# A change to a kernel

A Trainium2 kernel in raw Bass. Each change is traced through the code before it is run; then its result is given, and at the end why.

## The inputs

From the reference program:

~~~python
kernel_name = 'mk_flamingo_gated_d1_seqx_r8_808dc8'
~~~

The reference program's inputs, by name, type and shape:

~~~text
x: float32 [2, 512, 128]
ctx_1024: float32 [2, 32, 128]
g_xattn: float32 [1]
g_ffn: float32 [1]
L0_xattn_Wq: float32 [128, 128]
L0_xattn_bq: float32 [128]
L0_xattn_Wk: float32 [128, 128]
L0_xattn_bk: float32 [128]
L0_xattn_Wv: float32 [128, 128]
L0_xattn_bv: float32 [128]
L0_xattn_Wo: float32 [128, 128]
L0_ffn_Wg: float32 [8, 128]
L0_ffn_W1: float32 [8, 128, 512]
L0_ffn_b1: float32 [8, 512]
L0_ffn_W2: float32 [8, 512, 128]
L0_ffn_b2: float32 [8, 128]
~~~

## The kernel

This version passes the check below. Parts that the changes do not touch are left out, as marked.

~~~python
from contextlib import ExitStack
import concourse.bass as bass
from concourse import mybir
ALU = mybir.AluOpType
ACT = mybir.ActivationFunctionType
AX = mybir.AxisListType
F32 = mybir.dt.float32
F16 = mybir.dt.float16
I32 = mybir.dt.int32
U32 = mybir.dt.uint32
BF16 = mybir.dt.bfloat16
LN_EPS = 1e-5
K_SCALE = 16.0
P_LOG_SCALE = 5.545177444479562
O_SCALE = 16.0
WO_SCALE = 16.0
W_SCALE = 256.0
H_SCALE = 16.0
B2_SCALE = 256.0
def gated_block(nc, x, ctx_in, g_xattn, g_ffn, Wq, bq, Wk, bk, Wv, bv, Wo, Wg, W1, b1, W2, b2, out):
    B, N, D = x.shape
    M = ctx_in.shape[1]
    H = 16
    HD = D // H
    E, _, I = W1.shape
    P = 128
    T = N // P
    G = H * M // P
    HG = H // G
    C = I // P
    VC = HG * HD + HG
    BIAS_ROWS = 33
    MAX_ROWS = 32 + H
# ... lines 34 to 37 left out
    W1_HI, W1_LO, W2_HI, W2_LO, B2_AT, B1_AT = 0, I, 2 * I, 3 * I, 4 * I, 4 * I + D
    WR = B1_AT + 2 * C
    B2_ROWS = 33
    assert (B, N, D, M, E, I) == (2, 512, 128, 32, 8, 512)
    R_WG, R_B1, R_ALL = 0, E, E + E * C
    C_SMALL = 2 * D
    assert NB * P >= N * K2 and SPARE == 7
    with ExitStack() as stack:
        def sb(name, shape, dt):
            return stack.enter_context(nc.sbuf_tensor(name, shape, dt))
        def sem(name):
            return stack.enter_context(nc.semaphore(name))
        bank = [stack.enter_context(nc.psum_tensor(f"bank{i}", [P, 512], F32)) for i in range(8)]
        ones = sb("ones", [P, P], F32)
# ... lines 52 to 55 left out
        group_mask = sb("group_mask", [P, G, HG], F32)
        neg_sel = sb("neg_sel", [MAX_ROWS, G, HG, M], BF16)
        expert_no = sb("expert_no", [P, E], F32)
        ident_h = sb("ident_h", [P, P], F16)
        before = sb("before", [P, P], F16)
# ... lines 61 to 66 left out
        x_sb = sb("x_sb", [P, B, T, D], F32)
# ... lines 68 to 73 left out
        g_row = sb("g_row", [1, 2], F32)
        b2_sb = sb("b2_sb", [B2_ROWS, E, D], F32)
        wkT = sb("wkT", [P, D], F32)
        turned = sb("turned", [P, C_SMALL + R_ALL], F32)
        wvT, woT, smallT = turned[:, 0:D], turned[:, D:2 * D], turned[:, C_SMALL:C_SMALL + R_ALL]
        ctxT = sb("ctxT", [P, B * M], F32)
        ctxT4 = sb("ctxT4", [P, B, HG, M], F32)
# ... lines 81 to 85 left out
        wo32 = sb("wo32", [P, D], F32)
        wo_hi = sb("wo_hi", [P, D], F16)
# ... lines 88 to 93 left out
        v32 = sb("v32", [P, B, D], F32)
        vr = sb("vr", [P, B, G, VC], F16)
        v_lo = sb("v_lo", [P, B, G, HG * HD], F16)
# ... lines 97 to 101 left out
        xln = sb("xln", [P, B, T, D], F32)
# ... lines 103 to 107 left out
        p32 = sb("p32", [P, B, G, N], F32)
        p_hi = sb("p_hi", [P, B, G, N], F16)
# ... lines 110 to 137 left out
        raw1 = sb("raw1", [P, E, I], F32)
        raw2 = sb("raw2", [P, E, C * D], F32)
        wall = sb("wall", [P, E * WR // 2], U32)
        spare_raw = sb("spare_raw", [P, SPARE * WR // 2], U32)
        wall_e = wall[:, :].bitcast(F16).rearrange("p (e w) -> p e w", e=E)
        spare_w = spare_raw[:, :].bitcast(F16).rearrange("p (j w) -> p j w", j=SPARE)
        unit = sb("unit", [P, B * D], F32)
        z_rows = sb("z_rows", [P, B, NB, 2 * D], F16)
        zTb = raw1[:, :, :].rearrange("p e i -> p (e i)").bitcast(F16)[:, 0:NBLK * 2 * P].rearrange(
            "p (n h t) -> p n h t", n=NBLK, h=2)
        h32 = [p32[:, 0, i, :].rearrange("p (c t) -> p c t", c=C) for i in range(3)]
        h_hl = p32[:, 1, 0:3, :].rearrange("p g n -> p (g n)").bitcast(F16).rearrange(
            "p (h i c t) -> p h i c t", h=2, i=3, c=C)
        h_hi, h_lo = h_hl[:, 0], h_hl[:, 1]
        taken = [p_hi[:, b].rearrange("p g n -> p (g n)").bitcast(F32).rearrange("p (t k d) -> p t k d", t=T, k=K2)
                 for b in range(B)]
# ... lines 154 to 159 stand in the diff
        ld_ctx, ld_wk, ld_wvo, ld_small, ld_wq, ld_bk, ld_bq, ld_bv, ld_g, ld_b2 = (
            sem(n) for n in ("ld_ctx", "ld_wk", "ld_wvo", "ld_small", "ld_wq", "ld_bk", "ld_bq", "ld_bv", "ld_g",
                             "ld_b2"))
        ld_w = [sem(f"ld_w{e}") for e in range(E)]
        stored = sem("stored")
        pool_step, w_step, max_consts, neg_sel_done, group_mask_done, route_consts, zeros_done, b2_cleared = (
            sem(n) for n in ("pool_step", "w_step", "max_consts", "neg_sel_done", "group_mask_done", "route_consts",
# ... lines 167 to 174 stand in the diff
            sem(n) for n in ("kbd_done", "kq_ps", "bias_row_ps", "bias_col_ps"))
        kq_hi_done, kq_lo_done, bias_hi_done, bias_lo_done, bias_col_done, v_done = (
            sem(n) for n in ("kq_hi_done", "kq_lo_done", "bias_hi_done", "bias_lo_done", "bias_col_done",
                             "v_done"))
        v32_done, v_step, sums_done = sem("v32_done"), sem("v_step"), sem("sums_done")
        wo32_done, wo_hi_done, wo_lo_done = sem("wo32_done"), sem("wo_hi_done"), sem("wo_lo_done")
        dve_step = sem("dve_step")
        xln_done, xT_ps, x_hi_done, x_lo_done = (sem(n) for n in ("xln_done", "xT_ps", "x_hi_done", "x_lo_done"))
# ... lines 183 to 190 stand in the diff
        logits_ps, pick_done, gap_done, th_done, rank_ps, slot_done, spare_done = (
            sem(n) for n in ("logits_ps", "pick_done", "gap_done", "th_done", "rank_ps", "slot_done", "spare_done"))
        b2_hi_done, b2_done, b1_done = sem("b2_hi_done"), sem("b2_done"), sem("b1_done")
        cleared = [sem(f"cleared{b}") for b in range(B)]
        scattered = [sem(f"scattered{b}") for b in range(B)]
        z_loaded = [[sem(f"z_loaded{b}_{i}") for i in range(3)] for b in range(B)]
        spare_loaded = [sem(f"spare_loaded{j}") for j in range(SPARE)]
        kept = [sem(f"kept{b}") for b in range(B)]
        gathered = [[sem(f"gathered{b}_{t}") for t in range(T)] for b in range(B)]
        w_hi_act, w_split = sem("w_hi_act"), sem("w_split")
        turn_ps, turn_done, up_ps, gelu_done, hi_done, lo_done, down_ps, o_kept = (
            sem(n) for n in ("turn_ps", "turn_done", "up_ps", "gelu_done", "hi_done", "lo_done", "down_ps", "o_kept"))
        out_done = sem("out_done")
        tok = x.rearrange("b (p t) d -> p b t d", t=T)
        out_tok = out.rearrange("b (p t) d -> p b t d", t=T)
        wkT_bank = bank[3][:, 0:D]
        turned_bank = bank[5][:, 0:C_SMALL + R_ALL]
        ctxT_bank = bank[1][:, 0:B * M]
        bq33_bank = bank[6][:, 0:BIAS_ROWS]
        kT_bank = bank[2][:, 0:B * M]
        g_bank = bank[5][:, C_SMALL + R_ALL:C_SMALL + R_ALL + 2]
# ... lines 212 to 218 stand in the diff
        maxT_bank = [bank[5], bank[7]]
        half_bank = [bank[0], bank[1]]
        route_bank = bank[6]
        up_bank = [bank[2], bank[3], bank[7]]
        turn_bank = [bank[4], bank[0]]
        down_bank = [bank[5], bank[1]]
        Z_LOADS = [(0, 4), (4, 8), (8, NB)]
        STORES = [(0, 4), (4, 8), (8, 12), (12, NB)]
# ... lines 227 to 232 stand in the diff
        def _(sp):
            sp.dma_start(wk_sb[:, :], Wk).then_inc(ld_wk, 16)
            sp.dma_start(x_sb[:, 0], tok[:, 0]).then_inc(ld_x[0], 16)
            sp.dma_start(qkv_rows[:, 1, :], bk.rearrange("(a d) -> a d", a=1)).then_inc(ld_bk, 16)
            sp.dma_start(wq_sb[:, :], Wq).then_inc(ld_wq, 16)
            sp.dma_start(qkv_rows[:, 0, :], bq.rearrange("(a d) -> a d", a=1)).then_inc(ld_bq, 16)
            sp.dma_start(x_sb[:, 1], tok[:, 1]).then_inc(ld_x[1], 16)
# ... lines 240 to 242 left out
            sp.dma_start(smalls[R_B1:R_B1 + E * C, :], b1.rearrange("e (c i) -> (e c) i", i=P)).then_inc(ld_small, 16)
            sp.dma_start(g_row[0:1, 0:1], g_xattn.rearrange("(a d) -> a d", a=1)).then_inc(ld_g, 16)
            sp.dma_start(g_row[0:1, 1:2], g_ffn.rearrange("(a d) -> a d", a=1)).then_inc(ld_g, 16)
            sp.dma_start(qkv_rows[:, 2, :], bv.rearrange("(a d) -> a d", a=1)).then_inc(ld_bv, 16)
            for e in range(E):
                sp.dma_start(raw1[:, e, :], W1[e]).then_inc(ld_w[e], 16)
                sp.dma_start(raw2[:, e, :].rearrange("p (c d) -> p c d", c=C),
                             W2[e].rearrange("(c p) d -> p c d", p=P)).then_inc(ld_w[e], 16)
# ... lines 251 to 296 left out
        def _(pool):
            gp = nc.gpsimd
            gp.memset(ones[:, :], 1.0).then_inc(pool_step, 1)
            pool.wait_ge(pool_step, 1)
            gp.affine_select(out=ident[:, :], in_=ones[:, :], pattern=[[-1, P]], compare_op=ALU.is_equal, fill=0.0,
                             base=0, channel_multiplier=1).then_inc(ident_done, 1)
            gp.memset(sel33[:, :], 0.0).then_inc(pool_step, 1)
            gp.memset(head_mask[:, :], K_SCALE * HD ** -0.5).then_inc(pool_step, 1)
            gp.memset(neg_half[:, :], -0.5).then_inc(pool_step, 1)
            pool.wait_ge(pool_step, 4)
            for r in (0, 32):
                gp.memset(sel33[:, r:r + 1], 1.0).then_inc(sel33_done, 1)
            gp.affine_select(out=head_mask[:, :], in_=head_mask[:, :], pattern=[[-HD, H]], compare_op=ALU.is_ge,
                             fill=0.0, base=0, channel_multiplier=1).then_inc(pool_step, 1)
            pool.wait_ge(pool_step, 5)
            gp.affine_select(out=head_mask[:, :], in_=head_mask[:, :], pattern=[[HD, H]], compare_op=ALU.is_ge,
                             fill=0.0, base=HD - 1, channel_multiplier=-1).then_inc(head_mask_done, 1)
            gp.memset(ones33[:, :], 1.0).then_inc(ones33_done, 1)
            gp.memset(group_mask[:, :, :], 1.0).then_inc(pool_step, 1)
# ... lines 316 to 343 stand in the diff
                             base=0, channel_multiplier=-1).then_inc(route_consts, 1)
            gp.memset(ones_h[:, :], 1.0).then_inc(route_consts, 1)
            gp.memset(pick[:, :, :, :, :], 0.0).then_inc(route_consts, 1)
            gp.iota(expert_no[:, :], [[1, E]], base=0, channel_multiplier=0,
                    allow_small_or_imprecise_dtypes=True).then_inc(route_consts, 1)
            gp.iota(spare_end[:, :, :], [[P, SPARE], [-P, E - 1]], base=P * (E - 2), channel_multiplier=0,
                    allow_small_or_imprecise_dtypes=True).then_inc(route_consts, 1)
            for k in range(4):
                gp.memset(fills[:, :, k], P * (k + 1.0) if k < 3 else -1.0).then_inc(route_consts, 1)
# ... lines 353 to 400 stand in the diff
                pool.wait_ge(slot_done, b + 1)
                for t in range(T):
                    for k in range(K2):
                        gp.indirect_dma_start(
                            sent[b], bass.IndirectOffsetOnAxis(ap=slot[:, b, t, k:k + 1], axis=0),
                            rows[:, b, t, :], None).then_inc(scattered[b], 16)
# ... lines 407 to 419 left out
        def _(act):
            ac = nc.scalar
# ... lines 422 to 428 left out
            def weights_high(e, *which):
                act.wait_ge(ld_w[e], 32)
                for n in which or range(2):
                    raw, hi = ((raw1, W1_HI), (raw2, W2_HI))[n]
                    ac.activation(wall_e[:, e, hi:hi + I], raw[:, e, :], ACT.Copy, scale=W_SCALE).then_inc(w_hi_act, 1)
            def kq_high(b):
                high_half(kq_hi[:, b, :], kq_bank[b][:, :], kq_ps, b + 1, kq_hi_done)
            def bias_high(b):
                high_half(bias33[:, b, :], bias_row_bank[b][0:BIAS_ROWS, :], bias_row_ps, b + 1, bias_hi_done)
            def bias_columns(b):
                act.wait_ge(bias_col_ps, b + 1)
                ac.activation(bias_col[:, b, :], bias_col_bank[b][:, 0:G], ACT.Copy, bias=P_LOG_SCALE,
                              scale=1.0 / K_SCALE).then_inc(bias_col_done, 1)
            def max_rows(b):
                act.wait_ge(maxT_ps, b + 1)
                ac.copy(maxT[:, b, :], maxT_bank[b][0:MAX_ROWS, 0:N // 2].bitcast(BF16)).then_inc(maxT_done, 1)
            def exponentials(b, g):
                act.wait_ge(scoresT_ps, b * G + g + 1)
                ac.activation(p32[:, b, g, :], scoresT_bank[g % 2][:, :], ACT.Exp, bias=bias_col[:, b, g:g + 1],
                              scale=1.0 / K_SCALE).then_inc(exp_done, 1)
            def p_high(b, g):
                act.wait_ge(exp_done, b * G + g + 1)
                ac.copy(p_hi[:, b, g, :], p32[:, b, g, :]).then_inc(p_hi_done, 1)
# ... lines 452 to 467 left out
            def gelus(n):
# ... lines 469 to 472 left out
                for c in range(C):
                    if j < E:
                        bias = smallT[:, R_B1 + j * C + c:R_B1 + j * C + c + 1]
                    else:
                        bias = spare_w[:, j - E, B1_AT + 2 * c:B1_AT + 2 * c + 2].bitcast(F32)
                        act.wait_ge(spare_loaded[j - E], 16 * (b + 1))
                    ac.activation(h32[n % 3][:, c, :], up_bank[n % 3][:, c * P:(c + 1) * P], ACT.Gelu, bias=bias,
                                  scale=1.0 / W_SCALE).then_inc(gelu_done, 1)
            act.wait_ge(wkT_ps, 1)
            ac.copy(wkT[:, :], wkT_bank).then_inc(wkT_done, 1)
            act.wait_ge(ctxT_ps, 1)
            ac.copy(ctxT[:, :], ctxT_bank).then_inc(ctxT_done, 1)
            act.wait_ge(bq33_ps, 1)
            ac.copy(bq33[:, :], bq33_bank).then_inc(bq33_done, 1)
# ... lines 487 to 530 stand in the diff
            for g in range(G):
                exponentials(1, g)
# ... lines 533 to 540 stand in the diff
            z_whole(1)
            keep_turned(0)
            gelus(0)
            keep_turned(1)
            gelus(1)
            for n in range(2, NBLK):
# ... lines 547 to 552 left out
        @block.tensor
        def _(pe):
            te = nc.tensor
            def product(out_, a_hi, a_lo, b_hi, b_lo, start=True, stop=True):
                te.matmul(out_, a_hi, b_hi, start=start, stop=False, skip_group_check=True)
                te.matmul(out_, a_hi, b_lo, start=False, stop=False, skip_group_check=True)
# ... lines 559 to 564 stand in the diff
            def keys(b):
                pe.wait_ge(kbd_done, b + 1)
                te.matmul(kq_bank[b][:, :], wq_sb[:, :], k_bd[:, b].rearrange("p h m -> p (h m)"), start=True,
                          stop=True).then_inc(kq_ps, 1)
            def bias_row(b):
                te.matmul(bias_row_bank[b][0:BIAS_ROWS, :], bq33[:, :], k_bd[:, b].rearrange("p h m -> p (h m)"),
                          start=True, stop=True).then_inc(bias_row_ps, 1)
            def scores(b, *tiles):
                for t in tiles:
                    if t == 0:
                        pe.wait_ge(x_hi_done, b + 1)
                        pe.wait_ge(x_lo_done, b + 1)
                        pe.wait_ge(kq_hi_done, b + 1)
                        pe.wait_ge(kq_lo_done, b + 1)
                    n = b * T + t
                    if n >= 2:
                        pe.wait_ge(max_done, n - 1)
                    rows = slice(t * P, (t + 1) * P)
                    product(scores_bank[n % 2][:, :], x_hi[:, b, rows], x_lo[:, b, rows], kq_hi[:, b, :],
                            kq_lo[:, b, :], stop=False)
                    if t == 0:
                        pe.wait_ge(bias_lo_done, b + 1)
                    te.matmul(scores_bank[n % 2][:, :], ones33[:, :], bias33[:, b, :], start=False, stop=True,
                              skip_group_check=True).then_inc(scores_ps, 1)
            def bias_columns(b):
                pe.wait_ge(bias_lo_done, b + 1)
                for g in range(G):
                    t_ = te.matmul(bias_col_bank[b][:, g:g + 1], bias33[:, b, g * P:(g + 1) * P], ones33[:, 0:1],
                                   start=True, stop=True)
                t_.then_inc(bias_col_ps, 1)
            def transpose_max(b):
                pe.wait_ge(max_split, b + 1)
                pe.wait_ge(bias_col_done, b + 1)
                for t in range(T):
                    t_ = te.transpose(maxT_bank[b][0:MAX_ROWS, t * P // 2:(t + 1) * P // 2].bitcast(BF16),
                                      max_hl[:, b, t, :], ident_b[:, :])
                t_.then_inc(maxT_ps, 1)
            def begin_transposed(b, g):
                n = b * G + g
                if n >= 2:
                    pe.wait_ge(exp_done, n - 1)
# ... lines 606 to 608 left out
            def less_maxima(b, g):
                pe.wait_ge(maxT_done, b + 1)
                pe.wait_ge(neg_sel_done, 1)
                te.matmul(scoresT_bank[(b * G + g) % 2][:, :], neg_sel[:, g].rearrange("p h m -> p (h m)"),
                          maxT[:, b, :], start=False, stop=True, skip_group_check=True).then_inc(scoresT_ps, 1)
            def scores_transposed(b, *groups):
                for g in groups:
# ... lines 616 to 622 stand in the diff
                    pe.wait_ge(p_lo_done, 2 * G)
                    pe.wait_ge(zT_done, 2)
                for half in range(2):
                    for u in range(2):
                        t = 2 * half + u
                        rows = slice(t * P, (t + 1) * P)
                        for g in range(G):
                            at = (u * G + g) * VC
                            first = u == 0 and g == 0
                            last = u == 1 and g == G - 1
                            full = half_bank[half][:, at:at + VC]
# ... lines 634 to 665 left out
            def ranks(b):
                pe.wait_ge(route_consts, 14)
                pe.wait_ge(pick_done, b + 1)
                at = B * T * E + b * (T + 1) * E
# ... lines 670 to 678 left out
            def turn(m):
# ... lines 680 to 684 left out
                for i, n in enumerate(TURNS[m]):
# ... lines 686 to 689 left out
                    for h in range(2):
                        at = (2 * i + h) * P // 2
# ... lines 692 to 714 left out
            def down(n):
# ... lines 716 to 720 left out
                if b == 0 and j < E:
                    pe.wait_ge(w_split, 2 * j + 2)
                w = weights_of(n)
                out_ = down_bank[n % 2][:, 0:D]
                te.matmul(out_, b2_rows[:, :], w[:, B2_AT:B2_AT + D], start=True, stop=False, skip_group_check=True)
                pe.wait_ge(lo_done, n + 1)
                for c in range(C):
                    t_ = product(out_, h_hi[:, n % 3, c, :], h_lo[:, n % 3, c, :],
# ... lines 729 to 739 stand in the diff
            pe.wait_ge(ld_bk, 16)
            te.matmul(kT_bank, qkv_rows[:, 1, :], ones[0:1, 0:B * M], start=False, stop=True).then_inc(kT_ps, 1)
# ... lines 742 to 780 stand in the diff
            scores(1, 1, 2)
            pe.wait_ge(v_done, 1)
            pe.wait_ge(sums_done, 1)
            values(0)
            bias_columns(1)
            scores(1, 3)
# ... lines 787 to 817 left out
        def _(dve):
# ... lines 819 to 834 left out
            def normalise(dst, src, b, value, done):
                dve.wait_ge(rstd_done, value)
                for t in range(T):
                    i_ = ve.tensor_scalar(dst[:, b, t, :], src[:, b, t, :], moments[:, b, t, 0:1],
                                          rstd[:, b, t:t + 1], ALU.subtract, ALU.mult)
                    if t % 2 == 1:
                        i_.then_inc(done, 1)
# ... lines 842 to 847 left out
            def x_low(b):
                low_half(x_lo[:, b, :], xT_bank[b][:, :], x_hi[:, b, :], x_hi_done, b + 1).then_inc(x_lo_done, 1)
            def keys_low(b):
                low_half(kq_lo[:, b, :], kq_bank[b][:, :], kq_hi[:, b, :], kq_hi_done, b + 1).then_inc(kq_lo_done, 1)
            def bias_low(b):
                low_half(bias33[32:33, b, :], bias_row_bank[b][32:33, :], bias33[32:33, b, :], bias_hi_done,
                         b + 1).then_inc(bias_lo_done, 1)
            def maxima(b, *tiles):
                for t in tiles:
                    n = b * T + t
                    dve.wait_ge(scores_ps, n + 1)
                    ve.tensor_reduce(maxes[:, b, t, :], scores_bank[n % 2][:, :].rearrange("p (h m) -> p h m", h=H),
                                     AX.X, ALU.max).then_inc(max_done, 1)
            def split_maxima(b):
                dve.wait_ge(max_done, T * (b + 1))
                link(ve.tensor_copy(max_hl[:, b, :, 0:H], maxes[:, b, :, :]))
                ve.tensor_tensor(max_hl[:, b, :, 32:32 + H], maxes[:, b, :, :], max_hl[:, b, :, 0:H],
                                 ALU.subtract).then_inc(max_split, 1)
            def wo_low():
                dve.wait_ge(wo_hi_done, 1)
                ve.scalar_tensor_tensor(out=wo_lo[:, :], in0=wo32[:, :], scalar=WO_SCALE, in1=wo_hi[:, :],
                                        op0=ALU.mult, op1=ALU.subtract).then_inc(wo_lo_done, 1)
            def b2_low():
                dve.wait_ge(b2_hi_done, 1)
                at = wall_e[32:33, :, B2_AT:B2_AT + D]
                ve.scalar_tensor_tensor(out=at, in0=b2_sb[32:33, :, :], scalar=B2_SCALE, in1=at, op0=ALU.mult,
                                        op1=ALU.subtract).then_inc(b2_done, 1)
            def gate_constants():
                dve.wait_ge(tanh_done, 1)
# ... lines 877 to 883 stand in the diff
                dve.wait_ge(pv_ps, 2 * b + half + 1)
                sums = half_bank[half][:, 0:2 * G * VC].rearrange("p (u c) -> p u c", c=VC)
                r_ = r_den[:, b, 2 * half:2 * half + 2].rearrange("p t g h -> p (t g) h")
                link(ve.reciprocal(r_, sums[:, :, HG * HD:VC]))
                ve.tensor_tensor(
                    o32[:, b, 2 * half:2 * half + 2, :].rearrange("p t (g h d) -> p (t g) h d", g=G, h=HG),
                    sums[:, :, 0:HG * HD].rearrange("p u (h d) -> p u h d", h=HG),
                    r_.unsqueeze(3).to_broadcast([P, 2 * G, HG, HD]), ALU.mult).then_inc(o_done, 1)
# ... lines 892 to 912 left out
            def choose(b):
                dve.wait_ge(route_consts, 14)
                dve.wait_ge(logits_ps, b + 1)
                at = b * T * E
                link(ve.tensor_copy(logits[:, b].rearrange("p t e -> p (t e)"), route_bank[:, at:at + T * E]))
                for t in range(T):
                    i_ = ve.max(top8[:, b, t, :], logits[:, b, t, :])
                link(i_)
                for t in range(T):
                    i_ = ve.max_index(top8_at[:, b, t, :], top8[:, b, t, :], logits[:, b, t, :])
                link(i_)
                wide = [P, T, K2, E]
                ve.tensor_tensor(pick[:, b, 0:T, :, :],
                                 expert_no[:, :].unsqueeze(1).unsqueeze(1).to_broadcast(wide),
                                 top8_at[:, b, :, 0:K2].unsqueeze(3).to_broadcast(wide),
                                 ALU.is_equal).then_inc(pick_done, 1)
                ve.tensor_tensor(gap[:, b, :], top8[:, b, :, 0], top8[:, b, :, 1], ALU.subtract).then_inc(gap_done, 1)
            def locate(b):
                dve.wait_ge(pick_done, b + 1)
                dve.wait_ge(rank_ps, b + 1)
                at = B * T * E + b * (T + 1) * E
                rank = route_bank[:, at:at + T * E].rearrange("p (t e) -> p t e", t=T)
                total = route_bank[:, at + T * E:at + (T + 1) * E]
                link(ve.tensor_tensor(fuller[:, :, :], total.unsqueeze(2).to_broadcast([P, E, 4]), fills[:, :, :],
                                      ALU.is_gt))
                link(ve.tensor_tensor(spare_cnt[:, :, :, :].rearrange("p e f k -> p e (f k)"),
                                      fuller[:, :, :].rearrange("p e k -> p (e k)").unsqueeze(1).to_broadcast(
                                          [P, E, E * 4]),
                                      spare_of[:, :, :, :].rearrange("p e f k -> p e (f k)"), ALU.mult))
                link(ve.tensor_reduce(spare_at[:, b, :], spare_cnt[:, :, :, :].rearrange("p e f k -> p e (f k)"),
                                      AX.X, ALU.add))
                link(ve.scalar_tensor_tensor(out=moved[:, :, :], in0=rank, scalar=float(P),
                                             in1=spare_at[:, b, :].unsqueeze(1).to_broadcast([P, T, E]),
                                             op0=ALU.is_ge, op1=ALU.mult))
                link(ve.tensor_tensor(place[:, :, :], moved[:, :, :], rank, ALU.add))
                link(ve.tensor_tensor(picked[:, :, :, :], pick[:, b, 0:T, :, :],
                                      place[:, :, :].unsqueeze(2).to_broadcast([P, T, K2, E]), ALU.mult))
                link(ve.tensor_reduce(inside[:, :, :], picked[:, :, :, :], AX.X, ALU.add))
                ve.scalar_tensor_tensor(out=slot[:, b], in0=top8_at[:, b, :, 0:K2], scalar=float(P),
                                        in1=inside[:, :, :], op0=ALU.mult, op1=ALU.add).then_inc(slot_done, 1)
                link(ve.tensor_tensor(ends[:, :, :], spare_at[0:1, b, 1:E].unsqueeze(1).to_broadcast(
                    [1, SPARE, E - 1]), spare_end[:, :, :], ALU.is_le))
                link(ve.tensor_reduce(spare_n[:, :], ends[:, :, :], AX.X, ALU.add))
                ve.tensor_copy(spare_e[:, b, :], spare_n[:, :]).then_inc(spare_done, 1)
# ... lines 957 to 969 left out
            def keep_out(n):
                dve.wait_ge(down_ps, n + 1)
                if n == 0:
                    dve.wait_ge(w_split, 2 * E)
                ve.tensor_copy(o_blk[:, n, :], down_bank[n % 2][:, 0:D]).then_inc(o_kept, 1)
            def finish(b):
                halves = ((0, 1), (2, 3))
                for tiles in halves:
                    for t in tiles:
                        dve.wait_ge(gathered[b][t], 16 * K2)
                        i_ = ve.scalar_tensor_tensor(out=half_y[:, t, :], in0=taken[b][:, t, 0, :],
                                                     scalar=w_1[:, b, t:t + 1], in1=x1[:, b, t, :], op0=ALU.mult,
                                                     op1=ALU.add)
                    link(i_)
                    for t in tiles:
                        i_ = ve.scalar_tensor_tensor(out=out_sb[:, b, t, :], in0=taken[b][:, t, 1, :],
                                                     scalar=w_2[:, b, t:t + 1], in1=half_y[:, t, :], op0=ALU.mult,
# ... lines 987 to 992 stand in the diff
            dve.wait_ge(head_mask_done, 1)
# ... lines 994 to 1024 stand in the diff
            maxima(1, 2)
            o_low(0)
            maxima(1, 3)
            split_maxima(1)
            residual(0)
# ... lines 1030 to 1039 stand in the diff
            weigh(0)
            normalise_heads(1, 0)
            normalise_heads(1, 1)
            o_low(1)
            residual(1)
            normalise(zln, x1, 1, B + 2, zln_done)
            split_rows(1)
            for n in range(NBLK):
                split_hidden(n)
                if n == 1:
                    choose(1)
# ... lines 1051 to 1076 left out
~~~

## The check

Each version is built for the chip and then run in the instruction-level simulator with its race detector on. The run must end, and the outputs must be finite and agree with the reference within bounds. A version can fail by a data race, a semaphore race, a deadlock, NaN or inf, wrong values, a read of memory that it has not written, or a refusal by the build. The simulator fills memory that was never written with NaN and refuses most reads of bytes that still belong to an earlier tile.

## Change 1, to the kernel above

~~~diff
--- before.py
+++ after.py
@@ -154,6 +154,7 @@
         o_blk = raw2[:, :, :].rearrange("p e i -> p (e i)")[:, 0:NBLK * D].rearrange("p (n d) -> p n d", n=NBLK)
         half_y = p_lo[:, 0, 0:2].rearrange("p g n -> p (g n)").bitcast(F32).rearrange("p (t d) -> p t d", t=T)
         out_sb = xln
+        warm = p_hi[:, 1, 0, :]
         sent = [nc.dram_tensor(f"sent{b}", [NB * P, 2 * D], F16).ap() for b in range(B)]
         made = [nc.dram_tensor(f"made{b}", [NB * P, D], F32).ap() for b in range(B)]
         ld_x = [sem(f"ld_x{b}") for b in range(B)]
@@ -167,8 +168,9 @@
                              "zeros_done", "b2_cleared"))
         wkT_ps, ctxT_ps, bq33_ps, turned_ps, kT_ps, v_ps, g_ps = (
             sem(n) for n in ("wkT_ps", "ctxT_ps", "bq33_ps", "turned_ps", "kT_ps", "v_ps", "g_ps"))
-        ident_done, head_mask_done, sel33_done, ones33_done = (
-            sem(n) for n in ("ident_done", "head_mask_done", "sel33_done", "ones33_done"))
+        ident_done, head_mask_done, sel33_done, ones33_done, warm_done, cleared_early = (
+            sem(n) for n in ("ident_done", "head_mask_done", "sel33_done", "ones33_done", "warm_done",
+                             "cleared_early"))
         wkT_done, ctxT_done, ctxT4_done, bq33_done, turned_done, tanh_done = (
             sem(n) for n in ("wkT_done", "ctxT_done", "ctxT4_done", "bq33_done", "turned_done", "tanh_done"))
         kbd_done, kq_ps, bias_row_ps, bias_col_ps = (
@@ -183,8 +185,8 @@
         var_done, rstd_done = sem("var_done"), sem("rstd_done")
         scores_ps, max_done, max_split, maxT_ps, maxT_done = (
             sem(n) for n in ("scores_ps", "max_done", "max_split", "maxT_ps", "maxT_done"))
-        scoresT_ps, exp_done, p_hi_done, p_lo_done, p_lo_pool = (
-            sem(n) for n in ("scoresT_ps", "exp_done", "p_hi_done", "p_lo_done", "p_lo_pool"))
+        scoresT_ps, exp_done, p_hi_done, p_hi_dve, p_lo_done = (
+            sem(n) for n in ("scoresT_ps", "exp_done", "p_hi_done", "p_hi_dve", "p_lo_done"))
         pv_ps, o_done, oT_ps, o_hi_done, o_lo_done, attn_ps = (
             sem(n) for n in ("pv_ps", "o_done", "oT_ps", "o_hi_done", "o_lo_done", "attn_ps"))
         zln_done, zT_ps, zT_done, rows_done = (sem(n) for n in ("zln_done", "zT_ps", "zT_done", "rows_done"))
@@ -212,7 +214,7 @@
         bias_col_bank = [bank[5], bank[7]]
         v_bank = bank[0][:, 0:B * D].rearrange("p (b d) -> p b d", b=B)
         kq_bank = [bank[4], bank[7]]
-        bias_row_bank = [bank[6], bank[6]]
+        bias_row_bank = [bank[6], bank[1]]
         xT_bank = [bank[0], bank[1]]
         scores_bank = [bank[2], bank[3]]
         scoresT_bank = [bank[4], bank[5]]
@@ -227,6 +229,7 @@
         TURNS = []
         for b in range(B):
             TURNS += [tuple(range(b * NB + j, b * NB + min(j + 2, NB))) for j in range(0, NB, 2)]
+        P_HI_DVE = [(0, 0), (0, 2)]
         HALVES = [slice(0, N // 2), slice(N // 2, N)]
         block = stack.enter_context(nc.Block())
         @block.sync
@@ -316,28 +319,54 @@
             gp.affine_select(out=ident_b[:, :], in_=ones[:, :], pattern=[[-1, P]], compare_op=ALU.is_equal, fill=0.0,
                              base=0, channel_multiplier=1).then_inc(max_consts, 1)
             gp.memset(max_hl[:, :, :, :], 0.0).then_inc(max_consts, 1)
-            gp.memset(neg_sel[:, :, :, :], 0.0).then_inc(pool_step, 1)
             def rstd_of(n):
                 pool.wait_ge(var_done, n + 1)
                 gp.tensor_tensor(rstd[:, n % B, :], var_eps[:, n % B, :], neg_half[:, :],
                                  ALU.pow).then_inc(rstd_done, 1)
-            rstd_of(0)
-            pool.wait_ge(pool_step, 7)
+            pool.wait_ge(cleared_early, 1)
+            pool.wait_ge(pool_step, 6)
             gp.affine_select(out=neg_sel[:, :, :, :], in_=neg_sel[:, :, :, :], pattern=[[-HG, G], [-1, HG], [0, M]],
                              compare_op=ALU.not_equal, fill=-1.0, base=0, channel_multiplier=1).then_inc(pool_step, 1)
             gp.affine_select(out=group_mask[:, :, :], in_=group_mask[:, :, :], pattern=[[0, G], [-M, HG]],
                              compare_op=ALU.is_ge, fill=0.0, base=0, channel_multiplier=1).then_inc(pool_step, 1)
+            rstd_of(0)
+            pool.wait_ge(xln_done, 2)
             gp.memset(unit[:, :], 1.0).then_inc(pool_step, 1)
             gp.memset(b2_sb[:, :, :], 0.0).then_inc(b2_cleared, 1)
             gp.memset(zeros[:, :], 0.0).then_inc(zeros_done, 1)
-            pool.wait_ge(pool_step, 9)
+            pool.wait_ge(pool_step, 8)
             gp.affine_select(out=neg_sel[:, :, :, :], in_=neg_sel[:, :, :, :], pattern=[[-HG, G], [-1, HG], [0, M]],
                              compare_op=ALU.not_equal, fill=-1.0, base=-32,
                              channel_multiplier=1).then_inc(neg_sel_done, 1)
             gp.affine_select(out=group_mask[:, :, :], in_=group_mask[:, :, :], pattern=[[0, G], [M, HG]],
                              compare_op=ALU.is_ge, fill=0.0, base=M - 1,
                              channel_multiplier=-1).then_inc(group_mask_done, 1)
-            pool.wait_ge(pool_step, 10)
+            rstd_of(1)
+            def split_weights(e, *which):
+                pool.wait_ge(ld_w[e], 32)
+                for n in which or range(2):
+                    raw, hi, lo = ((raw1, W1_HI, W1_LO), (raw2, W2_HI, W2_LO))[n]
+                    pool.wait_ge(w_hi_act, 2 * e + n + 1)
+                    gp.tensor_scalar(raw[:, e, :], raw[:, e, :], W_SCALE, 0.0, ALU.mult, ALU.add).then_inc(w_step, 1)
+                    pool.wait_ge(w_step, 2 * e + n + 1)
+                    gp.tensor_tensor(wall_e[:, e, lo:lo + I], raw[:, e, :], wall_e[:, e, hi:hi + I],
+                                     ALU.subtract).then_inc(w_split, 1)
+            split_weights(0, 0)
+            heads = [P, B, H, HD]
+            pool.wait_ge(group_mask_done, 1)
+            pool.wait_ge(v32_done, 1)
+            v_ = v32[:, :, :].rearrange("p b (h d) -> p b h d", h=H)
+            gp.tensor_tensor(v_, v_, group_mask[:, :, :].rearrange("p g h -> p (g h)").unsqueeze(1).unsqueeze(3)
+                             .to_broadcast(heads), ALU.mult).then_inc(v_step, 1)
+            v_ = v32[:, :, :].rearrange("p b (g c) -> p (b g) c", g=G)
+            v_hi = vr[:, :, :, 0:HG * HD].rearrange("p b g c -> p (b g) c")
+            pool.wait_ge(v_step, 1)
+            gp.tensor_tensor(v_hi, v_, unit[:, :].rearrange("p (u c) -> p u c", c=HG * HD),
+                             ALU.mult).then_inc(v_step, 1)
+            pool.wait_ge(v_step, 2)
+            gp.tensor_tensor(v_lo[:, :, :, :].rearrange("p b g c -> p (b g) c"), v_, v_hi,
+                             ALU.subtract).then_inc(v_done, 1)
+            pool.wait_ge(pool_step, 9)
             gp.affine_select(out=ident_h[:, :], in_=ones[:, :], pattern=[[-1, P]], compare_op=ALU.is_equal, fill=0.0,
                              base=0, channel_multiplier=1).then_inc(route_consts, 1)
             gp.affine_select(out=before[:, :], in_=ones[:, :], pattern=[[1, P]], compare_op=ALU.is_gt, fill=0.0,
@@ -353,48 +382,23 @@
             gp.memset(spare_of[:, :, :, :], float(P)).then_inc(pool_step, 1)
             gp.memset(b2_rows[:, :], 0.0).then_inc(pool_step, 1)
             gp.memset(wall_e[:, :, B2_AT:B2_AT + D], 0.0).then_inc(route_consts, 1)
-            pool.wait_ge(pool_step, 12)
+            pool.wait_ge(pool_step, 11)
             pool.wait_ge(route_consts, 11)
             for r in (0, 32):
                 gp.memset(b2_rows[r:r + 1, :], H_SCALE * W_SCALE / B2_SCALE).then_inc(route_consts, 1)
             pool.wait_ge(route_consts, 13)
             gp.affine_select(out=spare_of[:, :, :, :], in_=spare_of[:, :, :, :], pattern=[[1, E], [-1, E], [0, 4]],
                              compare_op=ALU.is_gt, fill=0.0, base=0, channel_multiplier=0).then_inc(pool_step, 1)
-            pool.wait_ge(pool_step, 13)
+            pool.wait_ge(pool_step, 12)
             gp.iota(spare_of[:, :, :, 3], [[-P // E, E], [0, E]], base=P * (E - 1) // E, channel_multiplier=0,
                     allow_small_or_imprecise_dtypes=True).then_inc(route_consts, 1)
-            def split_weights(e, *which):
-                pool.wait_ge(ld_w[e], 32)
-                for n in which or range(2):
-                    raw, hi, lo = ((raw1, W1_HI, W1_LO), (raw2, W2_HI, W2_LO))[n]
-                    pool.wait_ge(w_hi_act, 2 * e + n + 1)
-                    gp.tensor_scalar(raw[:, e, :], raw[:, e, :], W_SCALE, 0.0, ALU.mult, ALU.add).then_inc(w_step, 1)
-                    pool.wait_ge(w_step, 2 * e + n + 1)
-                    gp.tensor_tensor(wall_e[:, e, lo:lo + I], raw[:, e, :], wall_e[:, e, hi:hi + I],
-                                     ALU.subtract).then_inc(w_split, 1)
-            split_weights(0, 0)
-            rstd_of(1)
             split_weights(0, 1)
-            heads = [P, B, H, HD]
-            pool.wait_ge(group_mask_done, 1)
-            pool.wait_ge(v32_done, 1)
-            v_ = v32[:, :, :].rearrange("p b (h d) -> p b h d", h=H)
-            gp.tensor_tensor(v_, v_, group_mask[:, :, :].rearrange("p g h -> p (g h)").unsqueeze(1).unsqueeze(3)
-                             .to_broadcast(heads), ALU.mult).then_inc(v_step, 1)
-            v_ = v32[:, :, :].rearrange("p b (g c) -> p (b g) c", g=G)
-            v_hi = vr[:, :, :, 0:HG * HD].rearrange("p b g c -> p (b g) c")
-            pool.wait_ge(v_step, 1)
-            gp.tensor_tensor(v_hi, v_, unit[:, :].rearrange("p (u c) -> p u c", c=HG * HD),
-                             ALU.mult).then_inc(v_step, 1)
-            pool.wait_ge(v_step, 2)
-            gp.tensor_tensor(v_lo[:, :, :, :].rearrange("p b g c -> p (b g) c"), v_, v_hi,
-                             ALU.subtract).then_inc(v_done, 1)
             split_weights(1)
-            for e in range(2, 6):
+            pool.wait_ge(p_lo_done, G)
+            split_weights(2)
+            rstd_of(2)
+            for e in range(3, E):
                 split_weights(e)
-            rstd_of(2)
-            split_weights(6)
-            split_weights(7)
             def scatter(b):
                 pool.wait_ge(cleared[b], 16)
                 pool.wait_ge(rows_done, b + 1)
@@ -487,44 +491,38 @@
             kq_high(0)
             high_half(x_hi[:, 0, :], xT_bank[0][:, :], xT_ps, 1, x_hi_done)
             bias_high(0)
+            kq_high(1)
+            bias_high(1)
             act.wait_ge(turned_ps, 1)
             ac.copy(turned[:, :], turned_bank).then_inc(turned_done, 1)
             weights_high(0)
+            act.wait_ge(v_ps, 1)
+            ac.copy(v32[:, :, :], v_bank).then_inc(v32_done, 1)
             act.wait_ge(g_ps, 1)
             ac.activation(tanh_g[:, :], g_bank, ACT.Tanh).then_inc(tanh_done, 1)
             act.wait_ge(tanh_done, 1)
             ac.activation(wo32[:, :], woT, ACT.Copy, scale=tanh_g[:, 0:1]).then_inc(wo32_done, 1)
-            weights_high(1)
-            ac.copy(wall_e[:, :, B1_AT:B1_AT + 2 * C].bitcast(F32),
-                    smallT[:, R_B1:R_B1 + E * C].rearrange("p (e c) -> p e c", e=E)).then_inc(b1_done, 1)
             bias_columns(0)
-            act.wait_ge(wo32_done, 1)
-            ac.activation(wo_hi[:, :], wo32[:, :], ACT.Copy, scale=WO_SCALE).then_inc(wo_hi_done, 1)
             act.wait_ge(group_mask_done, 1)
             for b in range(B):
                 s_ = ac.activation(vr[:, b, :, HG * HD:VC], group_mask[:, :, :], ACT.Copy, scale=1.0 / O_SCALE)
             s_.then_inc(sums_done, 1)
-            kq_high(1)
-            weights_high(2)
+            weights_high(1)
+            act.wait_ge(wo32_done, 1)
+            ac.activation(wo_hi[:, :], wo32[:, :], ACT.Copy, scale=WO_SCALE).then_inc(wo_hi_done, 1)
             max_rows(0)
-            bias_high(1)
-            act.wait_ge(ld_b2, 32)
-            act.wait_ge(route_consts, 11)
-            ac.activation(wall_e[0:B2_ROWS, :, B2_AT:B2_AT + D], b2_sb[:, :, :], ACT.Copy,
-                          scale=B2_SCALE).then_inc(b2_hi_done, 1)
-            act.wait_ge(v_ps, 1)
-            ac.copy(v32[:, :, :], v_bank).then_inc(v32_done, 1)
             act.wait_ge(bias_col_done, 1)
             exponentials(0, 0)
-            p_high(0, 0)
-            for g in range(1, G):
-                exponentials(0, g)
-                p_high(0, g)
-            for e in (3, 4, 5):
-                weights_high(e)
+            exponentials(0, 1)
+            p_high(0, 1)
+            exponentials(0, 2)
+            exponentials(0, 3)
+            p_high(0, 3)
+            weights_high(2)
+            ac.copy(wall_e[:, :, B1_AT:B1_AT + 2 * C].bitcast(F32),
+                    smallT[:, R_B1:R_B1 + E * C].rearrange("p (e c) -> p e c", e=E)).then_inc(b1_done, 1)
+            weights_high(3)
             bias_columns(1)
-            weights_high(6)
-            weights_high(7)
             o_high(0)
             max_rows(1)
             act.wait_ge(bias_col_done, 2)
@@ -533,8 +531,14 @@
                 if g < 1:
                     p_high(1, g)
             z_whole(0)
+            for e in (4, 5, 6, 7):
+                weights_high(e)
             for g in range(1, G):
                 p_high(1, g)
+            act.wait_ge(ld_b2, 32)
+            act.wait_ge(route_consts, 11)
+            ac.activation(wall_e[0:B2_ROWS, :, B2_AT:B2_AT + D], b2_sb[:, :, :], ACT.Copy,
+                          scale=B2_SCALE).then_inc(b2_hi_done, 1)
             router_tanh(0)
             ac.activation(gelu_first[:, :], ones[:, 0:1], ACT.Gelu)
             o_high(1)
@@ -559,6 +563,8 @@
                 return te.matmul(out_, a_lo, b_hi, start=False, stop=stop, skip_group_check=True)
             def transpose_x(b):
                 pe.wait_ge(xln_done, 2 * (b + 1))
+                if b:
+                    pe.wait_ge(bias_lo_done, 2)
                 for t in range(T):
                     t_ = te.transpose(xT_bank[b][:, t * P:(t + 1) * P], xln[:, b, t, :], ident[:, :])
                 t_.then_inc(xT_ps, 1)
@@ -616,7 +622,7 @@
                     begin_transposed(b, g)
                     less_maxima(b, g)
             def values(b):
-                pe.wait_ge(p_hi_done, (b + 1) * G)
+                pe.wait_ge(p_hi_done, (b + 1) * G - len(P_HI_DVE))
                 if b == 0:
                     pe.wait_ge(p_lo_done, G)
                 else:
@@ -729,11 +735,17 @@
                                  w[:, W2_HI + c * D:W2_HI + (c + 1) * D], w[:, W2_LO + c * D:W2_LO + (c + 1) * D],
                                  start=False, stop=(c == C - 1))
                 t_.then_inc(down_ps, 1)
+            def stay_warm(n):
+                for _ in range(n):
+                    te.matmul(bank[7][:, :], warm[:, 0:P], warm[:, :], start=True, stop=True)
+            pe.wait_ge(warm_done, 1)
+            stay_warm(5)
             pe.wait_ge(ident_done, 1)
             pe.wait_ge(ld_wk, 16)
             te.transpose(wkT_bank, wk_sb[:, :], ident[:, :]).then_inc(wkT_ps, 1)
             pe.wait_ge(ld_ctx, 16)
             te.transpose(ctxT_bank, ctx_sb[:, :], ident[0:B * M, 0:B * M]).then_inc(ctxT_ps, 1)
+            stay_warm(1)
             pe.wait_ge(wkT_done, 1)
             pe.wait_ge(ctxT_done, 1)
             te.matmul(kT_bank, wkT[:, :], ctxT[:, :], start=True, stop=False)
@@ -742,39 +754,41 @@
             pe.wait_ge(sel33_done, 2)
             pe.wait_ge(ld_bq, 16)
             te.matmul(bq33_bank, qkv_rows[:, 0, :], sel33[:, :], start=True, stop=True).then_inc(bq33_ps, 1)
+            stay_warm(2)
             pe.wait_ge(ld_wq, 16)
             keys(0)
+            stay_warm(3)
             transpose_x(0)
             pe.wait_ge(bq33_done, 1)
             bias_row(0)
+            keys(1)
+            bias_row(1)
+            pe.wait_ge(kbd_done, 2)
+            pe.wait_ge(ones33_done, 1)
+            scores(0, 0, 1)
             pe.wait_ge(ld_wvo, 32)
             for w in range(2):
                 te.transpose(turned_bank[:, w * D:(w + 1) * D], wvo_sb[:, w, :], ident[:, :])
             pe.wait_ge(ld_small, 32)
             te.transpose(turned_bank[:, C_SMALL:C_SMALL + R_ALL], smalls[:, :],
                          ident[0:R_ALL, 0:R_ALL]).then_inc(turned_ps, 1)
-            pe.wait_ge(kbd_done, 2)
-            pe.wait_ge(ones33_done, 1)
-            scores(0, 0, 1)
-            pe.wait_ge(ld_g, 32)
+            scores(0, 2)
             pe.wait_ge(turned_done, 1)
-            te.matmul(g_bank, ones[0:1, :], g_row[:, :], start=True, stop=True).then_inc(g_ps, 1)
-            scores(0, 2, 3)
-            pe.wait_ge(tanh_done, 1)
-            bias_columns(0)
-            keys(1)
-            pe.wait_ge(bias_lo_done, 1)
-            bias_row(1)
-            pe.wait_ge(max_consts, 2)
-            transpose_max(0)
             pe.wait_ge(ctxT4_done, 1)
             pe.wait_ge(ld_bv, 16)
             for b in range(B):
                 te.matmul(v_bank[:, b, :], ctxT4[:, b].rearrange("p h m -> p (h m)"), wvT, start=True, stop=False)
                 t_ = te.matmul(v_bank[:, b, :], ones[0:1, :], qkv_rows[:, 2, :], start=False, stop=True)
             t_.then_inc(v_ps, 1)
+            scores(0, 3)
+            pe.wait_ge(ld_g, 32)
+            te.matmul(g_bank, ones[0:1, :], g_row[:, :], start=True, stop=True).then_inc(g_ps, 1)
+            pe.wait_ge(tanh_done, 1)
+            bias_columns(0)
+            transpose_x(1)
+            pe.wait_ge(max_consts, 2)
+            transpose_max(0)
             scores_transposed(0, 0)
-            transpose_x(1)
             scores_transposed(0, 1, 2)
             scores(1, 0)
             scores_transposed(0, 3)
@@ -877,7 +891,12 @@
                 ve.tensor_scalar(half_gate[:, 0:1], tanh_g[:, 1:2], 0.5 / (H_SCALE * W_SCALE), None, ALU.mult)
                 link(ve.tensor_scalar(half_gate[:, 1:2], tanh_g[:, 1:2], -0.5 / (H_SCALE * W_SCALE), None, ALU.mult))
             def p_low(b, g):
-                dve.wait_ge(p_hi_done, b * G + g + 1)
+                if (b, g) in P_HI_DVE:
+                    dve.wait_ge(exp_done, b * G + g + 1)
+                    ve.tensor_copy(p_hi[:, b, g, :], p32[:, b, g, :]).then_inc(p_hi_dve, 1)
+                    dve.wait_ge(p_hi_dve, P_HI_DVE.index((b, g)) + 1)
+                else:
+                    dve.wait_ge(p_hi_done, b * G + g + 1 - sum(at < (b, g) for at in P_HI_DVE))
                 ve.tensor_tensor(p_lo[:, b, g, :], p32[:, b, g, :], p_hi[:, b, g, :],
                                  ALU.subtract).then_inc(p_lo_done, 1)
             def normalise_heads(b, half):
@@ -987,6 +1006,8 @@
                                                      op1=ALU.add)
                     if b or tiles == halves[1]:
                         i_.then_inc(out_done, 1)
+            ve.memset(warm, 0.5).then_inc(warm_done, 1)
+            ve.memset(neg_sel[:, :, :, :], 0.0).then_inc(cleared_early, 1)
             dve.wait_ge(ld_x[0], 16)
             moments_of(0, stats_of(x_sb, 0, *range(T)))
             dve.wait_ge(kT_ps, 1)
@@ -994,31 +1015,32 @@
             apart(0)
             normalise(xln, x_sb, 0, 1, xln_done)
             apart(1)
+            dve.wait_ge(ctxT_done, 1)
+            ve.tensor_copy(ctxT4[:, :, :, :], ctxT[:, :].rearrange("p (b m) -> p b m", b=B).unsqueeze(2).to_broadcast(
+                [P, B, HG, M])).then_inc(ctxT4_done, 1)
+            keys_low(0)
+            x_low(0)
             dve.wait_ge(ld_x[1], 16)
             last_stats = stats_of(x_sb, 1, *range(T))
-            keys_low(0)
-            x_low(0)
             bias_low(0)
             moments_of(1, last_stats)
-            maxima(0, 0, 1)
+            maxima(0, 0)
+            bias_low(1)
+            maxima(0, 1)
+            normalise(xln, x_sb, 1, 2, xln_done)
             maxima(0, 2, 3)
             dve.wait_ge(max_consts, 2)
             split_maxima(0)
-            dve.wait_ge(ctxT_done, 1)
-            ve.tensor_copy(ctxT4[:, :, :, :], ctxT[:, :].rearrange("p (b m) -> p b m", b=B).unsqueeze(2).to_broadcast(
-                [P, B, HG, M])).then_inc(ctxT4_done, 1)
-            normalise(xln, x_sb, 1, 2, xln_done)
-            keys_low(1)
-            bias_low(1)
             dve.wait_ge(xT_ps, 2)
             ve.tensor_copy(x_hi[:, 1, :], xT_bank[1][:, :]).then_inc(x_hi_done, 1)
             x_low(1)
-            wo_low()
+            keys_low(1)
             p_low(0, 0)
             p_low(0, 1)
-            maxima(1, 0)
             p_low(0, 2)
             p_low(0, 3)
+            wo_low()
+            maxima(1, 0)
             maxima(1, 1)
             normalise_heads(0, 0)
             normalise_heads(0, 1)
@@ -1030,10 +1052,10 @@
             normalise(zln, x1, 0, B + 1, zln_done)
             split_rows(0)
             p_low(1, 0)
+            choose(0)
+            locate(0)
             p_low(1, 1)
-            choose(0)
             p_low(1, 2)
-            locate(0)
             p_low(1, 3)
             gate_constants()
             b2_low()
~~~

### Trace

1. The diff, in order.
 - `warm` names `p_hi[:, 1, 0, :]`, [128, 512] F16.
 - Semaphores `warm_done`, `cleared_early` and `p_hi_dve` arrive; `p_lo_pool` goes.
 - `bias_row_bank[1]` moves from bank 6 to bank 1.
 - `P_HI_DVE = [(0, 0), (0, 2)]` is new.
 - Pool: the `neg_sel` memset leaves, `pool_step` values drop by one, `rstd_of` calls, the v split and the weight splits move.
 - ACT: `kq_high(1)`, `bias_high(1)`, `v32`, weights, `b1` and `b2` move; two `p_high` calls go.
 - PE: `transpose_x(1)` gains a wait, the `values` threshold shrinks, `stay_warm` writes bank 7, and batch 1 keys, bias and v move.
 - DVE: two memsets come first, `p_low` makes two highs, and `ctxT4`, `keys_low(1)`, `bias_low(1)`, `wo_low` and `choose`/`locate` move.

2. `warm`: who writes it first? `ve.memset(warm, 0.5).then_inc(warm_done, 1)` is DVE's first instruction, and PE holds `pe.wait_ge(warm_done, 1)` before `stay_warm(5)`. Its output is a full 512 fp32 bank in bank 7, one matmul per bank, start and stop both set. The next write of these bytes is `p_high(1, 0)` on ACT, behind `exp_done` 5, which follows `scoresT_ps` 5, raised by PE long after the last warm matmul. Bank 7's first reader is `kq_high(1)`, behind `kq_ps` 2 from `keys(1)`, and `keys(1)` follows all 11 warm matmuls on PE. The Trainium skill's tensor page says matmuls complete in program order, so no warm write lands later.

3. `bias_row_bank[1]` in bank 1. The earlier tenant, `ctxT_bank`, is read by ACT; PE waited on `ctxT_done` before the kT matmul. The later tenant is `xT_bank[1]`. Could `transpose_x(1)` overwrite the row before both reads? It has `pe.wait_ge(bias_lo_done, 2)`; `bias_low(1)` itself waits for `bias_hi_done` 2. Both readers are covered, and DVE and ACT read in turn. Bank 6 keeps only batch 0.

4. Bank 7 holds batch 1 keys for longer now. `keys_low(1)` reads it on DVE after `x_low(1)`. The next writer is `bias_columns(1)`, after `values(0)`, which waits `p_lo_done` 4; DVE issues `p_low` after `keys_low(1)`, and `scores(1, 0)` has already waited `kq_lo_done` 2.

5. Bank 0: `v_bank` replaces `xT_bank[0]`. With `ctxT4` moved before `x_low(0)`, `ctxT4_done` no longer covers that read. PE has passed `pe.wait_ge(x_lo_done, 1)` and `x_hi_done` 1 in `scores(0, 0, 1)` before the v matmuls. Closed. Bank 5: turned is drained (`turned_done`) before `g_bank`, `tanh_done` precedes `bias_columns(0)`, and `transpose_max(0)` waits `bias_col_done` 1. `keys(1)` and `scores(0, 0)` reach banks 2 and 3 after `kbd_done` 2 and `wkT_done`.

6. Pool counts. `ones` 1; three memsets 4; first `head_mask` select 5; `group_mask` memset 6. Wait 6, then the selects give 7 (`neg_sel`) and 8 (`group_mask`); `unit` gives 9. Wait 8 guards the second selects. `spare_of` and `b2_rows` give 10 and 11; wait 11; the next select gives 12; wait 12. All match. `neg_sel` is cleared by DVE, and `pool.wait_ge(cleared_early, 1)` stands before the first select.

7. Suspicion: `v_hi` reads `unit`, yet `pool.wait_ge(pool_step, 9)` now stands after the v split. Is the memset ordered? Between them Pool executes `pool.wait_ge(group_mask_done, 1)`, raised by a select issued after the `unit` memset, and `w_step` 1, raised later still. The Trainium skill's GPSIMD page warns only that a different core's partitions may be stale; here both instructions take the same 128 partitions, each core its own 16. A core that completed its share of the select finished its share of the memset first, and the semaphore waits for all eight. So the wait on the later instruction covers the memset. `v_` and `v_hi` keep waits on `v_step` 1 and 2.

8. `P_HI_DVE` counts. ACT raises `p_hi_done` for (0,1), (0,3), then batch 1: 1, 2, 3 to 6. `p_low` waits: (0,1): 2 − 1 = 1; (0,3): 4 − 2 = 2; (1,0): 5 − 2 = 3; (1,3): 8 − 2 = 6. DVE waits `exp_done` 1 and 3 and its own `p_hi_dve` 1 and 2. `values(0)` waits 2 and `values(1)` waits 6; the DVE highs are covered by `p_lo_done` 4, raised by subtractions after those copies. All agree.

9. Deadlock, first phase. DVE: memsets, moments(0), kT, keys; Pool `rstd_of(0)` needs only `var_done` 1. Pool then waits `xln_done` 2, which needs `rstd_done` 1, already given. `moments_of(1)` precedes `maxima`, so `rstd_of(1)` is free before `split_weights(0, 0)`. `bias_low(1)` after `maxima(0, 0)` needs `bias_high(1)`, which ACT reaches before `turned_ps`; PE issues `bias_row(1)` before the scores. `scores(0, 2)` wants `max_done` 1 and `scores(0, 3)` wants 2; `maxima(0, 1)` precedes `normalise(xln, x_sb, 1, ...)`. No cycle.

10. Second phase. PE `scores(1, 0)` wants `max_done` 3 and the batch 1 lows; all precede `p_low(0, 0)`. `p_low(0, 3)` needs `scores_transposed(0, 3)`, issued after `scores(1, 0)`, which needs no batch 1 maximum. `scores(1, 2)` wants `max_done` 5, from `maxima(1, 0)`, after `p_low(0, 3)`; no loop. ACT's `weights_high(0)` feeds `split_weights(0, 0)`, and `v32` follows it on ACT without needing that split. Pool's `p_lo_done` 4 and `rstd_of(2)` depend on neither later split, as `values(0)` uses only `v_done` and `sums_done`.

11. `choose(0)` and `locate(0)` now precede `p_low(1, 1)`. They need logits and ranks on PE, whose order is left out. In the old order both preceded `p_low(1, 3)`, hence `values(1)` with its `p_lo_done` 8; no printed PE wait lies between p_low(1, 0) and (1, 3) counts. ACT's `z_whole(0)` stands before `p_high(1, 1)`. `b2_low` comes after `p_low(1, 3)`, and ACT raises `b2_hi_done` after the batch 1 highs, before `router_tanh(0)`. The b2 load's place is left out; it needs `b2_cleared`, which Pool reaches once `xln_done` is 2.

12. Weights: ACT still runs experts 0 to 7 in order, so `w_hi_act` 2e + n + 1 matches; Pool runs (0,0), (0,1), 1, 2, then 3 to 7, keeping `w_step` and `w_split`. Scatter still follows every split. The `b1` copy moves within ACT after `turned_done` and touches its own columns.

13. No fault is found. The riskiest access is the read of `unit` ahead of its old wait, closed by `pool.wait_ge(group_mask_done, 1)`; next is bank 1, closed by `bias_lo_done` 2. Left-out PE lines keep some doubt. The forecast is that the version passes.

Verdict before the run: it passes the check (chance of passing: 80 in 100).

### Result

The version passed the check. It also gave the right result on a Trainium2 chip.

## Why change 1 passed

A near version deadlocked:

~~~text
DeadlockException: Deadlock detected!
simulate(): machine quiescent with 37 timeline(s) still parked — deadlock:
  core 0 I-1116: parked on SemWait { wait: SyncWait { sync_type: semaphore, id: 155, ant_name: Some("bias_lo_done"), wait_mode: sem_ge_imm, wait_value: Some(2), wait_reg: None }, receive_overhead_ns: 29 }
  core 0 I-2441: parked on SemWait { wait: SyncWait { sync_type: semaphore, id: 178, ant_name: Some("p_hi_done"), wait_mode: sem_ge_imm, wait_value: Some(2), wait_reg: None }, receive_overhead_ns: 7 }
[cut]
~~~

From that version to this one:

~~~diff
--- before.py
+++ after.py
@@ -215,5 +215,5 @@
         v_bank = bank[0][:, 0:B * D].rearrange("p (b d) -> p b d", b=B)
         kq_bank = [bank[4], bank[7]]
-        bias_row_bank = [bank[6], bank[6]]
+        bias_row_bank = [bank[6], bank[1]]
         xT_bank = [bank[0], bank[1]]
         scores_bank = [bank[2], bank[3]]
@@ -492,4 +492,6 @@
             high_half(x_hi[:, 0, :], xT_bank[0][:, :], xT_ps, 1, x_hi_done)
             bias_high(0)
+            kq_high(1)
+            bias_high(1)
             act.wait_ge(turned_ps, 1)
             ac.copy(turned[:, :], turned_bank).then_inc(turned_done, 1)
@@ -510,5 +512,4 @@
             ac.activation(wo_hi[:, :], wo32[:, :], ACT.Copy, scale=WO_SCALE).then_inc(wo_hi_done, 1)
             max_rows(0)
-            kq_high(1)
             act.wait_ge(bias_col_done, 1)
             exponentials(0, 0)
@@ -518,5 +519,4 @@
             exponentials(0, 3)
             p_high(0, 3)
-            bias_high(1)
             weights_high(2)
             ac.copy(wall_e[:, :, B1_AT:B1_AT + 2 * C].bitcast(F32),
@@ -564,4 +564,6 @@
             def transpose_x(b):
                 pe.wait_ge(xln_done, 2 * (b + 1))
+                if b:
+                    pe.wait_ge(bias_lo_done, 2)
                 for t in range(T):
                     t_ = te.transpose(xT_bank[b][:, t * P:(t + 1) * P], xln[:, b, t, :], ident[:, :])
@@ -760,5 +762,6 @@
             pe.wait_ge(bq33_done, 1)
             bias_row(0)
-            stay_warm(3)
+            keys(1)
+            bias_row(1)
             pe.wait_ge(kbd_done, 2)
             pe.wait_ge(ones33_done, 1)
@@ -786,8 +789,5 @@
             pe.wait_ge(max_consts, 2)
             transpose_max(0)
-            keys(1)
             scores_transposed(0, 0)
-            pe.wait_ge(bias_lo_done, 1)
-            bias_row(1)
             scores_transposed(0, 1, 2)
             scores(1, 0)
@@ -1025,5 +1025,7 @@
             bias_low(0)
             moments_of(1, last_stats)
-            maxima(0, 0, 1)
+            maxima(0, 0)
+            bias_low(1)
+            maxima(0, 1)
             normalise(xln, x_sb, 1, 2, xln_done)
             maxima(0, 2, 3)
@@ -1038,5 +1040,4 @@
             p_low(0, 2)
             p_low(0, 3)
-            bias_low(1)
             wo_low()
             maxima(1, 0)
~~~

The riskiest spot is `scores(1, 0)`, which PE issues before `scores_transposed(0, 3)`. At `t == 0` it runs `pe.wait_ge(bias_lo_done, b + 1)`, a wait for 2.

The near version's DVE ran `bias_low(1)` only after `p_low(0, 3)`. That `p_low` waits for `p_hi_done` 2, raised by `p_high(0, 3)`, which follows `exponentials(0, 3)`. The exponential waits for `scoresT_ps` 4, from the `scores_transposed(0, 3)` queued behind the waiting PE. ACT's `bias_high(1)` also stood after `p_high(0, 3)`, so ACT's order closed a second ring. The message shows both ends: I-1116 on `bias_lo_done` 2 (likely PE in `scores(1, 0)`) and I-2441 on `p_hi_done` 2 (likely DVE in `p_low(0, 3)`). ACT's wait is not in the lines shown.

Here `bias_low(1)` stands between `maxima(0, 0)` and `maxima(0, 1)`, `bias_high(1)` before the `turned_ps` wait, and `bias_row(1)` before `scores(0, 0, 1)`. None of them needs batch 0's exponentials. The row now sits in bank 1, so `pe.wait_ge(bias_lo_done, 2)` in `transpose_x(1)` keeps the transpose off it until both readers finish. The deciding rule, in-order queues closing a ring of waits, comes from the code and the message.

The trace in hindsight. The forecast was right. Step 10 decided it: the batch 1 lows "all precede `p_low(0, 0)`", and step 9 put `bias_high(1)` ahead of `turned_ps`.

Step 5 is false at "`keys(1)` and `scores(0, 0)` reach banks 2 and 3": `keys(1)` writes `kq_bank[1]`, bank 7; of the two, only the scores write banks 2 and 3. Step 10 is false at "`values(0)` uses only `v_done` and `sums_done`": its path also waits for `p_hi_done` 2 and `p_lo_done` 4. Neither depends on a later split, so its conclusion stands.

Step 11 rested on left-out PE lines for `choose(0)` and `locate(0)`, and guessed that the b2 load needs `b2_cleared`. The pass settles that this order does not deadlock. The chip result was right too.

To carry over. When a producer is moved on an in-order engine, follow each wait on its result and check that nothing queued ahead of the producer needs work queued behind that wait. When its buffer moves to another PSUM bank, check that the bank's next writer waits for every reader.
